# A change to a kernel

A Trainium2 kernel in Tile for eight cores. Each change is traced through the code before it is run; then its result is given, and at the end why.

## The inputs

From the reference program:

~~~python
kernel_name = 'mk_conv_preact_d2_conv_nchw256_4bc721'
~~~

The reference program's inputs, by name, type and shape, before any split over the cores:

~~~text
x: bfloat16 [8, 256, 64, 64]
L0_conv_w_qkv: bfloat16 [768, 256, 1, 1]
L0_conv_w_dw: bfloat16 [768, 1, 5, 5]
L0_conv_w_pw: bfloat16 [768, 8, 1, 1]
L0_conv_w_proj: bfloat16 [256, 512, 1, 1]
L1_conv_weight: bfloat16 [256, 256, 3, 3]
L1_conv_bias: bfloat16 [256]
~~~

## The kernel

This version passes the check below.

~~~python
import numpy as np
import ml_dtypes
import concourse.bass as bass
from concourse import mybir
from concourse.libnrt import PhysicalAddress
from concourse.replica_groups import get_dma_mask_from_physical, logical_to_physical_core_id
BF = mybir.dt.bfloat16
F16 = mybir.dt.float16
F32 = mybir.dt.float32
ALU = mybir.AluOpType
ACTF = mybir.ActivationFunctionType
E = mybir.EngineType
GN_EPS = 1e-5
ATT_EPS = 1e-15
POOLY = (2, 5)
def input_shard_spec():
    return {"x": (("core_a", "core_b", "hbm"), None, None, None)}
def _constants():
    p = np.arange(128)
    parts = []
    offs = {}
    def put(name, a):
        full = np.zeros((128, a.shape[1]), np.float32)
        full[: a.shape[0]] = a
        offs[name] = (sum(q.shape[1] for q in parts), a.shape[1])
        parts.append(full)
    put("ident", np.eye(128))
    gA = (p // 64) * 8 + p % 8
    put("mask1", (gA[:, None] == gA[None, :]).astype(np.float32))
    put("mask2", ((p[:, None] // 32 == p[None, :] // 32) & (p[:, None] % 4 == p[None, :] % 4)).astype(np.float32))
    put("sel2", (p[:, None] // 4 == np.arange(32)[None, :]).astype(np.float32))
    c64 = np.arange(64)
    put("selA", (c64[None, :] % 16 == gA[:, None]).astype(np.float32))
    put("selB", (c64[None, :] % 16 == p[:, None] // 8).astype(np.float32))
    for kind, g in enumerate((gA, p // 8)):
        for par in range(2):
            put(f"bc{kind}{par}", (p[:, None] % 32 == 16 * par + g[None, :]).astype(np.float32))
    q = np.arange(64)
    e = [((q[:, None] == q[None, :] // 8) & (q[None, :] % 8 == d)).astype(np.float32) for d in range(8)]
    s = [(q[:, None] == 8 * o + q[None, :] // 8).astype(np.float32) for o in range(8)]
    c2 = np.concatenate(e + s, 1).astype(ml_dtypes.bfloat16)
    cb = np.concatenate(parts, 1).astype(ml_dtypes.bfloat16)
    g8 = (p[:, None] // 8 == p[None, :] // 8).astype(np.float32) / 8
    s2 = (p[:, None] // 4 == np.arange(32)[None, :]).astype(np.float32)
    cf = np.concatenate([g8, s2], 1).astype(np.float32)
    return cb, offs, cf, c2
def kernel(tc, ins, outs):
    nc = tc.nc
    x, out = ins["x"], outs[0]
    wq_d, wd_d, wp_d = ins["L0_conv_w_qkv"], ins["L0_conv_w_dw"], ins["L0_conv_w_pw"]
    wj_d, w3_d, b3_d = ins["L0_conv_w_proj"], ins["L1_conv_weight"], ins["L1_conv_bias"]
    cb, offs, cf, c2 = _constants()
    cb_d = nc.inline_tensor(cb, name="cbf16")
    cf_d = nc.inline_tensor(cf, name="cf32")
    c2_d = nc.inline_tensor(c2, name="c2bf16")
    I32 = mybir.dt.int32
    alt = [0]
    def evac(o, i, relu=False, eng=None):
        if eng is None:
            alt[0] += 1
            eng = "v" if alt[0] % 2 else "s"
        if eng == "v":
            if relu:
                nc.vector.tensor_scalar(o, i, 0.0, None, ALU.max)
            else:
                nc.vector.tensor_copy(o, i)
        else:
            nc.scalar.activation(o, i, ACTF.Relu if relu else ACTF.Copy)
    keep = tc.sbuf_pool(name="keep", bufs=1)
    with keep as kp:
        CB = kp.tile([128, cb.shape[1]], BF, name="CB")
        CF = kp.tile([128, cf.shape[1]], F32, name="CF")
        xt = kp.tile([128, 2, 64, 64], BF, name="xt")
        W3 = kp.tile([128, 2, 9, 256], F16, name="W3")
        bias = kp.tile([128, 2], F32, name="bias")
        b16 = kp.tile([128, 2], BF, name="b16")
        WX = kp.tile([128, 4, 256], BF, name="WX")
        WPA = kp.tile([128, 2, 256], BF, name="WPA")
        WPB = kp.tile([128, 8, 256], BF, name="WPB")
        DEN = kp.tile([128, 4, 2, 32], BF, name="DEN")
        epsA = kp.tile([128, 1], F32, name="epsA")
        st1 = kp.tile([128, 2, 5, 6], F32, name="st1")
        sa1 = kp.tile([128, 2, 2], F32, name="sa1")
        mv1 = kp.tile([128, 2, 2], F32, name="mv1")
        st2 = kp.tile([128, 2, 2, 8], F32, name="st2")
        def C(name):
            o, w = offs[name]
            return CB[:, o:o + w]
        def xload(eng, kt, hf):
            eng.dma_start(out=xt[:, kt, hf * 16:(hf + 1) * 16, :], in_=x[0, kt * 128:(kt + 1) * 128, hf * 16:(hf + 1) * 16, :])
        for kt, hf in ((0, 0), (0, 3), (0, 2), (0, 1), (1, 0), (1, 3), (1, 2), (1, 1)):
            xload(nc.sync, kt, hf)
        nc.vector.memset(epsA[:], ATT_EPS)
        nc.gpsimd.memset(DEN[:], 0.0)
        G1 = CF[:, 0:128]
        G4K = kp.tile([128, 128], F32, name="G4K")[:]
        def group_norm_affine(ps, w, sums, tag, n):
            nc.tensor.matmul(ps, lhsT=w, rhs=sums, start=True, stop=True)
            sm = kp.tile([128, 12], F32, name=f"sm{tag}")
            t, v, y, nm = (sm[:, 2 * i:2 * i + n] for i in (2, 3, 4, 5))
            g = sm[:, 0:2 * n]
            nc.vector.tensor_copy(g, ps)
            nc.vector.tensor_tensor(t, g[:, 0:n], g[:, 0:n], ALU.mult)
            nc.vector.scalar_tensor_tensor(v, g[:, n:2 * n], GN_EPS, t, ALU.add, ALU.subtract)
            nc.vector.tensor_scalar(v, v, GN_EPS, None, ALU.max)
            nc.vector.tensor_scalar(y.bitcast(I32), v.bitcast(I32), 1, None, ALU.logical_shift_right)
            nc.vector.tensor_scalar(y.bitcast(I32), y.bitcast(I32), -1, 0x5F375A86, ALU.mult, ALU.add)
            for _ in range(2):
                nc.vector.tensor_tensor(t, y, y, ALU.mult)
                nc.vector.scalar_tensor_tensor(t, t, -0.5, v, ALU.mult, ALU.mult)
                nc.vector.scalar_tensor_tensor(y, t, 1.5, y, ALU.add, ALU.mult)
            return g[:, 0:n], y, nm
        cwp = tc.sbuf_pool(name="cw", bufs=1, side="right")
        cw = cwp.__enter__()
        with tc.sbuf_pool(name="ph1", bufs=1) as p1, tc.sbuf_pool(name="big", bufs=10) as bg, \
                tc.psum_pool(name="ps", bufs=1) as pp:
            def pa(name):
                return pp.tile([128, 2, 512], F32, name=name, tag="pa", bufs=2)
            def pb(name, dt=F32):
                return pp.tile([128, 512 if dt == F32 else 1024], dt, name=name, tag="pb", bufs=4)
            def big(name, shape, dt=BF):
                return bg.tile(shape, dt, name=name, tag="big")
            WqT = cw.tile([128, 2, 6, 128], BF, name="WqT")
            WT = cw.tile([128, 48, 5, 8, 4], BF, name="WT")
            D = [cw.tile([128, 8, 8, 68], BF, name=f"D{i}") for i in range(4)]
            w3n = p1.tile([128, 256, 9], BF, name="w3n")
            dwT = cw.tile([128, 48, 5, 4], BF, name="dwT")
            pwT = cw.tile([128, 48, 8], BF, name="pwT")
            S = {}
            blocks = [(0, 0), (0, 1), (1, 0), (2, 0), (1, 1), (2, 1)]
            for b in blocks:
                S[b] = big(f"S{b[0]}{b[1]}", [128, 8, 8, 68])
            X = big("X", [128, 4386])
            Y = big("Y", [128, 4386])
            wqn = X[:, 0:1536].rearrange("p (t i) -> p t i", t=6)
            dw8 = X[0:8, 1536:3936].rearrange("p (s g e) -> p s g e", s=3, g=32)
            wjb = Y[:, 0:2048].rearrange("p (t f r) -> p t f r", t=2, r=4)
            CB2 = Y[0:64, 2048:3072].rearrange("p (t f) -> p t f", f=64)
            pwn = Y[0:32, 3072:3264]
            pT = Y[0:64, 3264:3360].rearrange("p (s g) -> p s g", s=3)
            wjn = Y[:, 3360:4384].rearrange("p (t f) -> p t f", t=2)
            Q = {}
            def midx(s, h):
                return s * 2 + h
            nc.gpsimd.dma_start(out=CB[:, 0:128], in_=cb_d[:, 0:128])
            nc.gpsimd.dma_start(out=CF[:], in_=cf_d[:, :])
            nc.sync.dma_start(out=wqn, in_=wq_d[:, :, 0, 0].rearrange("(t p) i -> p t i", p=128))
            nc.sync.dma_start(out=pwn, in_=wp_d[:, :, 0, 0].rearrange("(g f) c -> g (f c)", f=24))
            nc.sync.dma_start(out=CB2, in_=c2_d[:, :].rearrange("p (t f) -> p t f", f=64))
            dw5 = wd_d[:, 0, :, :].rearrange("(g s c) a b -> s c g (a b)", s=3, c=8)
            for s in range(3):
                nc.sync.dma_start(out=dw8[:, s], in_=dw5[s])
            nc.sync.dma_start(out=CB[:, 128:], in_=cb_d[:, 128:])
            nc.sync.dma_start(out=wjn, in_=wj_d[:, :, 0, 0].rearrange("(t p) f -> p t f", p=128))
            nc.sync.dma_start(out=b16[:], in_=b3_d[:].rearrange("(t p) -> p t", p=128))
            w3v = w3_d[:].rearrange("(t p) i a b -> t p (i a b)", p=128)
            nc.sync.dma_start(out=w3n[:].rearrange("p i a -> p (i a)"), in_=w3v[0])
            for b in blocks:
                v = S[b][:].rearrange("p r k x -> p (r k) x")
                nc.gpsimd.memset(v[:, :, 0:2], 0.0)
                nc.gpsimd.memset(v[:, :, 66:68], 0.0)
            for i, t in enumerate(D):
                nc.gpsimd.memset(t[:, :, 7 * (i % 2), :], 0.0)
            sink = p1.tile([128, 1536], BF, name="sink")[:]
            nc.gpsimd.tensor_scalar(G4K, G1, 1.0 / 4096, None, ALU.mult)
            order = tc.manual_schedule(engines={E.Activation, E.DVE, E.PE, E.SP})
            order.__enter__()
            nc.scalar.activation(sink[:, 0:1], epsA[:], ACTF.Ln)
            for kt in range(2):
                xin = xt[:, kt, 40:64, :].rearrange("p a b -> p (a b)")
                nc.scalar.activation(sink[:], xin, ACTF.Copy, scale=1.0 / 4096, accum_out=sa1[:, 0, kt:kt + 1])
                nc.scalar.activation(sink[:], xin, ACTF.Square, scale=1.0 / 64, accum_out=sa1[:, 1, kt:kt + 1])
            for (kt, c) in ((0, 0), (0, 1), (0, 2), (0, 3), (0, 4), (1, 0), (1, 1), (1, 4), (1, 2), (1, 3)):
                nc.vector.bn_stats(st1[:, kt, c, :], xt[:, kt, c * 8:(c + 1) * 8, :].rearrange("p a b -> p (a b)"))
                if (kt, c) == (1, 2):
                    nc.vector.bn_aggr(mv1[:, :, 0], st1[:, 0].rearrange("p a b -> p (a b)"))
            nc.vector.bn_aggr(mv1[:, :, 1], st1[:, 1].rearrange("p a b -> p (a b)"))
            msq = kp.tile([128, 2], F32, name="msq")
            nc.vector.tensor_tensor(msq[:], mv1[:, 0, :], mv1[:, 0, :], ALU.mult)
            nc.vector.tensor_tensor(mv1[:, 1, :], mv1[:, 1, :], msq[:], ALU.add)
            sums1 = kp.tile([128, 4], F32, name="sums1")
            nc.vector.scalar_tensor_tensor(sums1[:], mv1[:].rearrange("p a k -> p (a k)"), 5.0 / 8, sa1[:].rearrange("p a k -> p (a k)"), ALU.mult, ALU.add)
            ps1 = pb("gnps")
            mu, rs, nm = group_norm_affine(ps1[:, 0:4], G1, sums1[:], "1", 2)
            xn = [big(f"xn{kt}", [128, 8, 8, 64]) for kt in range(2)]
            for rp in range(4):
                for kt in range(2):
                    xv = xt[:, kt].rearrange("p (k r) x -> p k (r x)", r=8)[:, :, rp * 128:(rp + 1) * 128]
                    nc.vector.tensor_scalar(xn[kt][:].rearrange("p k r x -> p k (r x)")[:, :, rp * 128:(rp + 1) * 128], xv, mu[:, kt:kt + 1], rs[:, kt:kt + 1], ALU.subtract, ALU.mult)
            for kt in range(2):
                t = pb("tq", BF)
                for ti in range(6):
                    nc.tensor.transpose(t[:, ti * 128:(ti + 1) * 128], wqn[:, ti, kt * 128:(kt + 1) * 128], C("ident"))
                v = t[:, 0:768].rearrange("p (g q s c) -> p s g c q", g=4, q=8, s=3)
                w = WqT[:, kt].rearrange("p m (g c q) -> p (m g) c q", g=2, c=8)
                for s in range(3):
                    evac(w[:, s * 4:s * 4 + 4], v[:, s], eng="s")
            def qkv(s, h, eng=None):
                m = midx(s, h)
                for rp in range(4):
                    if rp % 2 == 0:
                        t2 = pa("qk")
                        ts = [t2[:, 0, :], t2[:, 1, :]]
                    else:
                        ts = [pb("qk")[:] for r2 in range(2)]
                    for r2 in range(2):
                        for kt in range(2):
                            nc.tensor.matmul(ts[r2].rearrange("p (k x) -> p k x", k=8), lhsT=WqT[:, kt, m, :], rhs=xn[kt][:, :, 2 * rp + r2, :], start=(kt == 0), stop=(kt == 1))
                    if rp % 2 == 0:
                        evac(S[s, h][:, 2 * rp:2 * rp + 2, :, 2:66].rearrange("p r k x -> p (r k) x"), t2[:].rearrange("p r (k x) -> p (r k) x", k=8), eng=eng)
                    else:
                        for r2 in range(2):
                            evac(S[s, h][:, 2 * rp + r2, :, 2:66], ts[r2].rearrange("p (k x) -> p k x", k=8), eng=eng if r2 == 0 else None)
            qkv(0, 0, "s")
            t = pb("tpt", BF)
            for s in range(3):
                nc.tensor.transpose(t[0:64, s * 32:s * 32 + 32], pwn[:, s * 64:s * 64 + 64], C("ident")[0:32, 0:32])
            evac(pT.rearrange("p s g -> p (s g)"), t[0:64, 0:96], eng="s")
            t = pb("tpw")
            for o in range(8):
                for gp in range(2):
                    nc.tensor.matmul(t[gp * 64:gp * 64 + 64, o * 48:o * 48 + 48].rearrange("p (m q) -> p m q", q=8), lhsT=CB2[:, 8 + o, :], rhs=pT.rearrange("p s (h g q) -> p g (s h) q", h=2, g=2)[:, gp], start=True, stop=True)
            evac(pwT[:].rearrange("p i o -> p o i"), t[:, 0:384].rearrange("p (o i) -> p o i", o=8), eng="s")
            dwv = dw8.rearrange("p s (h g q) (a b) -> p g (s h) q a b", h=2, g=2, a=5)
            for ry in range(4):
                t = pb("tdw")
                for gp in range(2):
                    for dy in range(5):
                        nc.tensor.matmul(t[gp * 64:gp * 64 + 64, 0:240].rearrange("p (m q x) -> p m q x", m=6, q=8), lhsT=CB2[0:8, ry + dy, :], rhs=dwv[:, gp, :, :, dy, :], start=(dy == 0), stop=(dy == 4))
                evac(dwT[:, :, :, ry], t[:, 0:240].rearrange("p (i x) -> p i x", i=48), eng="s")
            for m0_ in (0, 16, 32):
                for dx in range(5):
                    nc.gpsimd.tensor_tensor(WT[:, m0_:m0_ + 16, dx, :, :], dwT[:, m0_:m0_ + 16, dx, None, :].to_broadcast([128, 16, 8, 4]), pwT[:, m0_:m0_ + 16, :, None].to_broadcast([128, 16, 8, 4]), ALU.mult)
            dq = [0]
            def relayout(s, h, pool=POOLY):
                ds = []
                sv = S[s, h][:].rearrange("p r k x -> p r (k x)")
                for cp in range(2):
                    d = D[dq[0] % 4]
                    dq[0] += 1
                    dv = d[:].rearrange("(i y) g k x -> y i g (k x)", y=8)
                    for yy in range(8):
                        eng = nc.gpsimd if yy in pool else nc.sync
                        if cp == 0:
                            src = sv[:, (yy - 2) % 8]
                            if yy >= 2:
                                eng.dma_start(out=dv[yy], in_=src)
                            else:
                                eng.dma_start(out=dv[yy][:, :, 68:544], in_=src[:, 0:476])
                        else:
                            src = sv[:, (yy + 2) % 8]
                            if yy < 6:
                                eng.dma_start(out=dv[yy], in_=src)
                            else:
                                eng.dma_start(out=dv[yy][:, :, 0:476], in_=src[:, 68:544])
                    ds.append(d)
                return ds
            DD = {}
            DD[0, 0] = relayout(0, 0, ())
            qkv(0, 1)
            DD[0, 1] = relayout(0, 1, ())
            qkv(1, 0)
            qkv(2, 0)
            order.__exit__(None, None, None)
            order = tc.manual_schedule(engines={E.PE, E.SP})
            order.__enter__()
            def proj_weights():
                for ot in range(2):
                    nc.gpsimd.tensor_copy(wjb[:, ot], wjn[:, ot, 256:512][:, :, None].to_broadcast([128, 256, 4]))
                for h in range(2):
                    t = pb("tj", BF)
                    for ot in range(2):
                        src = wjn[:, ot, h * 128:(h + 1) * 128].rearrange("p (g q e) -> p g e q", g=2, q=8)
                        wja = cw.tile([128, 2, 8, 8], BF, name="wja", bufs=2)
                        nc.gpsimd.tensor_copy(wja[:], src)
                        nc.tensor.transpose(t[:, ot * 128:(ot + 1) * 128], wja[:].rearrange("p g a b -> p (g a b)"), C("ident"))
                    evac(WPA[:, h, :], t[:, 0:256], eng="s")
                    yield
                for b2 in range(4):
                    t = pb("tj2", BF)
                    for b in range(2):
                        blk = 2 * b2 + b
                        h, gqh, gp = blk // 4, (blk // 2) % 2, blk % 2
                        for ot in range(2):
                            c0 = (16 * h + gp * 8 + gqh * 4) * 8
                            nc.tensor.transpose(t[:, (b * 2 + ot) * 128:(b * 2 + ot + 1) * 128], wjb[:, ot, c0:c0 + 32, :].rearrange("p a b -> p (a b)"), C("ident"))
                    evac(WPB[:, 2 * b2:2 * b2 + 2, :].rearrange("p b f -> p (b f)"), t[:, 0:512], eng="s")
                    yield
            A = {}
            def conv5(s, h, last=False):
                m = midx(s, h)
                a = big(f"A{s}{h}", [128, 4, 2, 512])
                A[s, h] = a
                for n in range(4):
                    cp, gqh = (n % 2, n // 2) if last else (n // 2, n % 2)
                    d = DD[s, h][cp]
                    if True:
                        t = pa("c5")
                        for dx in range(5):
                            for j in range(4):
                                for gp in range(2):
                                    nc.tensor.matmul(
                                        t[32 * j:32 * j + 32, gp, :].rearrange("p (k x) -> p k x", k=8),
                                        lhsT=WT[gp * 64:gp * 64 + 64, m * 8 + gqh * 4 + j, dx, :, :].rearrange("p o r -> p (o r)"),
                                        rhs=d[gp * 64:gp * 64 + 64, gqh * 4 + j, :, dx:dx + 64],
                                        start=(dx == 0), stop=(dx == 4))
                        evac(a[:, gqh * 2:gqh * 2 + 2, cp, :], t[:], relu=(s == 0))
                    yield
            def transposed(res, name, src_fn, relu, ones, n):
                w = 129 if ones else 128
                kt_ = big(name, [128, n, w])
                res.append(kt_)
                if ones:
                    nc.gpsimd.memset(kt_[:, :, 128:129], 1.0)
                for c0 in range(0, n, 8):
                    cn = min(8, n - c0)
                    t = pb("tt", BF)
                    for c in range(cn):
                        nc.tensor.transpose(t[:, c * 128:(c + 1) * 128], src_fn(c0 + c), C("ident"))
                    evac(kt_[:, c0:c0 + cn, 0:128], t[:, 0:cn * 128].rearrange("p (c f) -> p c f", f=128), relu=relu)
                    yield
            kcs = p1.tile([128, 16], F32, name="kcs")
            fold_bd = [p1.tile([128, 128], BF, name=f"bd{i}") for i in range(2)]
            fold_t1 = [p1.tile([128, 128], BF, name=f"t1{i}") for i in range(2)]
            def den_weights(i, sel, kc):
                for par in range(2):
                    nc.vector.tensor_scalar(DEN[:, i, par, 16 * par:16 * par + 16], C(sel)[:, 0:16], kc, None, ALU.mult)
            def attn_plain(h):
                def src(s):
                    v = S[s, h][:].rearrange("p r k x -> p (r k x)")
                    return lambda c: v[:, 128 * c:128 * c + 128]
                res = []
                yield from transposed(res, f"kT{h}", src(1), True, False, 34)
                yield from transposed(res, f"vT{h}", src(2), False, True, 34)
                kT, vT = res
                acc = pb("acc")
                for c in range(34):
                    nc.tensor.matmul(acc[:, 0:129], lhsT=kT[:, c, :], rhs=vT[:, c, 0:129], start=(c == 0), stop=(c == 33))
                bd, t1 = fold_bd[h], fold_t1[h]
                nc.vector.tensor_tensor(bd[:], acc[:, 0:128], C("mask1"), ALU.mult)
                kc = kcs[:, h:h + 1]
                nc.vector.tensor_copy(kc, acc[:, 128:129])
                den_weights(h, "selA", kc)
                yield
                t = pb("ft")
                nc.tensor.matmul(t[:, 0:128], lhsT=bd[:], rhs=C("ident"), start=True, stop=True)
                nc.scalar.activation(t1[:], t[:, 0:128], ACTF.Copy)
                yield
                t = pb("fw")
                nc.tensor.matmul(t[:, 0:256], lhsT=t1[:], rhs=WPA[:, h, :], start=True, stop=True)
                nc.scalar.activation(WX[:, h, :], t[:, 0:256], ACTF.Copy)
                yield
            AT = {}
            def agg_src(s, h):
                v = A[s, h][:].rearrange("p b c f -> p b (c f)")
                return lambda i: v[:, i // 8, (i % 8) * 128:(i % 8) * 128 + 128]
            def agg_k(h):
                AT[h] = []
                yield from transposed(AT[h], f"kTa{h}", agg_src(1, h), True, False, 32)
            def agg_v(h):
                yield from transposed(AT[h], f"vTa{h}", agg_src(2, h), False, True, 32)
            def agg_fold(h):
                kT, vT = AT[h]
                kq = pb("kq")
                bd = p1.tile([128, 4, 128], BF, name="bda", bufs=1)
                kc = kcs[:, 2 + h * 4:6 + h * 4]
                for b2 in range(2):
                    acc = pb("acc").rearrange("p (b f) -> p b f", b=2)
                    for b in range(2):
                        for c in range(8):
                            i = (2 * b2 + b) * 8 + c
                            nc.tensor.matmul(acc[:, b, 0:129], lhsT=kT[:, i, :], rhs=vT[:, i, 0:129], start=(c == 0), stop=(c == 7))
                    nc.vector.tensor_copy(kc[:, 2 * b2:2 * b2 + 2], acc[:, :, 128])
                    nc.vector.tensor_tensor(bd[:, 2 * b2:2 * b2 + 2], acc[:, :, 0:128], C("mask2")[:, None, :].to_broadcast([128, 2, 128]), ALU.mult)
                    yield
                for blk in range(4):
                    nc.tensor.matmul(kq[blk * 32:blk * 32 + 32, 0:1], lhsT=CF[:, 128:160], rhs=kc[:, blk:blk + 1], start=True, stop=True)
                t = pb("ft")
                for blk in range(4):
                    nc.tensor.matmul(t[:, blk * 32:blk * 32 + 32], lhsT=bd[:, blk], rhs=C("sel2"), start=True, stop=True)
                t1 = fold_t1[h]
                kd = kcs[:, 10 + h:11 + h]
                nc.vector.tensor_copy(kd, kq[:, 0:1])
                den_weights(2 + h, "selB", kd)
                nc.scalar.activation(t1[:], t[:, 0:128], ACTF.Copy)
                yield
                t = pb("fw")
                for blk in range(4):
                    nc.tensor.matmul(t[blk * 32:blk * 32 + 32, 0:256], lhsT=t1[:, blk * 32:blk * 32 + 32], rhs=WPB[:, h * 4 + blk, :], start=True, stop=True)
                nc.scalar.activation(WX[:, 2 + h, :], t[:, 0:256], ACTF.Copy)
                yield
            def q_back(h):
                Q[h] = big(f"Q{h}", [128, 8, 512])
                v = A[0, h][:].rearrange("(q y) b c f -> y b q c f", y=4)
                for blk in range(4):
                    for ry in range(4):
                        dst = Q[h][blk * 32:blk * 32 + 32, :, :].rearrange("p (c y) f -> y p c f", c=2)[ry]
                        (nc.sync if ry % 2 else nc.gpsimd).dma_start(out=dst, in_=v[ry, blk])
            def w3_prep(ot):
                for kt in range(2):
                    for t0, tn in ((0, 5), (5, 4)):
                        t = pb("t3", BF)
                        for tp in range(tn):
                            nc.tensor.transpose(t[:, tp * 128:(tp + 1) * 128], w3n[:, kt * 128:(kt + 1) * 128, t0 + tp], C("ident"))
                        nc.vector.tensor_scalar(W3[:, kt, t0:t0 + tn, ot * 128:(ot + 1) * 128], t[:, 0:tn * 128].rearrange("p (c f) -> p c f", f=128), 65504.0, -65504.0, ALU.min, ALU.max)
                        yield
            def attn_out_weights(i):
                h, kind = i % 2, i // 2
                q = [S[0, h][:, r, :, 2:66] if kind == 0 else Q[h][:, r, :].rearrange("p (k x) -> p k x", k=8) for r in range(8)]
                den = pb("den")
                for par in range(2):
                    for ct in range(4):
                        nc.tensor.matmul(den[32 * ct:32 * ct + 32, :].rearrange("p (k x) -> p k x", k=8), lhsT=DEN[:, i, par, :], rhs=q[2 * ct + par], start=(par == 0), stop=(par == 1))
                lnt = p1.tile([128, 512], F32, name="lnt", bufs=1)
                rec = p1.tile([128, 512], BF, name="rec", bufs=2)
                nc.scalar.activation(lnt[:], den[:], ACTF.Ln, bias=epsA[:, 0:1])
                nc.scalar.activation(rec[:], lnt[:], ACTF.Exp, scale=-1.0)
                if i == 2:
                    nc.scalar.activation(sink[:, 0:1], rec[:, 0:1], ACTF.Ln, bias=epsA[:, 0:1])
                yield
                yield
                yield
                for n, (par, ct) in enumerate((par, ct) for par in range(2) for ct in range(4)):
                    r = 2 * ct + par
                    t = pb("bc")
                    nc.tensor.matmul(t[:], lhsT=C(f"bc{kind}{par}")[32 * ct:32 * ct + 32], rhs=rec[32 * ct:32 * ct + 32, :], start=True, stop=True)
                    if ct % 2 or (i == 3 and ct == 2):
                        c = p1.tile([128, 512], BF, name="bcs", bufs=2)
                        nc.scalar.activation(c[:], t[:], ACTF.Copy)
                        nc.vector.tensor_tensor(q[r], c[:].rearrange("p (k x) -> p k x", k=8), q[r], ALU.mult)
                    else:
                        nc.vector.tensor_tensor(q[r], t[:].rearrange("p (k x) -> p k x", k=8), q[r], ALU.mult)
                    if n % 4 == 3 or (i < 3 and n % 2):
                        yield
            def relu_q(h):
                v = S[0, h][:].rearrange("p r k x -> p (r k x)")
                nc.vector.tensor_scalar(v, v, 0.0, None, ALU.max)
            def run(*gens):
                gens = list(gens)
                while gens:
                    gens = [g for g in gens if next(g, 0) != 0]
            def chain(*gens):
                for g in gens:
                    yield from g
            def some(g, n):
                for _ in range(n):
                    if next(g, 0) == 0:
                        return
                    yield
            qkv(1, 1)
            qkv(2, 1)
            run(conv5(0, 0), proj_weights())
            DD[1, 0] = relayout(1, 0)
            q_back(0)
            pl0 = attn_plain(0)
            run(conv5(0, 1), pl0)
            DD[2, 0] = relayout(2, 0)
            q_back(1)
            relu_q(0)
            pl1 = attn_plain(1)
            w30 = w3_prep(0)
            run(some(pl1, 5), w30)
            nc.sync.dma_start(out=w3n[:].rearrange("p i a -> p (i a)"), in_=w3v[1])
            ao0 = attn_out_weights(0)
            run(conv5(1, 0), some(pl1, 4), some(ao0, 4))
            DD[1, 1] = relayout(1, 1)
            run(conv5(2, 0), chain(pl1, agg_k(0)), ao0)
            DD[2, 1] = relayout(2, 1)
            relu_q(1)
            ao1 = attn_out_weights(1)
            run(agg_v(0), some(ao1, 1))
            run(conv5(1, 1), agg_fold(0), ao1)
            run(conv5(2, 1, last=True), agg_k(1), attn_out_weights(2))
            cwp.__exit__(None, None, None)
            xpp = tc.sbuf_pool(name="xpp", bufs=1, side="right", reuse_waits="tile")
            xp = xpp.__enter__().tile([128, 2, 66, 68], F16, name="xp")
            for kt in range(2):
                nc.gpsimd.memset(xp[:, kt, 0, :], 0.0)
                nc.gpsimd.memset(xp[:, kt, 65, :], 0.0)
                nc.gpsimd.memset(xp[:, kt, 1:65, 0:2], 0.0)
                nc.gpsimd.memset(xp[:, kt, 1:65, 66:68], 0.0)
            run(agg_v(1))
            w31 = w3_prep(1)
            run(agg_fold(1), some(w31, 2))
            rhs = [[S[0, 0][:, r, :, 2:66], S[0, 1][:, r, :, 2:66], Q[0][:, r, :], Q[1][:, r, :]] for r in range(8)]
            aow3 = attn_out_weights(3)
            PJ = {}
            def proj_mm(r, ot, i):
                if i == 0:
                    n = rows.index(r)
                    if n >= 4:
                        PJ[r, ot] = pb("pj")[:]
                    else:
                        if n % 2 == 0:
                            PJ[ot] = pa("pj")
                        PJ[r, ot] = PJ[ot][:, n % 2, :]
                t = PJ[r, ot]
                nc.tensor.matmul(t.rearrange("p (k x) -> p k x", k=8) if i < 2 else t, lhsT=WX[:, i, ot * 128:(ot + 1) * 128], rhs=rhs[r][i], start=(i == 0), stop=(i == 3))
            def proj_out(r, ot):
                t = PJ[r, ot]
                xv = xt[:, ot].rearrange("p (k r) x -> p r k x", r=8)[:, r]
                nc.vector.scalar_tensor_tensor(xv, t.rearrange("p (k x) -> p k x", k=8), 1.0, xv, ALU.mult, ALU.add, accum_out=st2[:, 0, ot, r:r + 1])
                nc.scalar.activation(sink[:, 0:512].rearrange("p (k x) -> p k x", k=8), xv, ACTF.Square, accum_out=st2[:, 1, ot, r:r + 1])
            def proj(r, ot):
                for i in range(4):
                    proj_mm(r, ot, i)
                proj_out(r, ot)
            fin = []
            def norm2(kt, ps2=None):
                sums2 = kp.tile([128, 2], F32, name=f"sums2{kt}")
                nc.vector.tensor_reduce(sums2[:], st2[:, :, kt, :], mybir.AxisListType.X, ALU.add)
                ps2 = pb("gnps2") if ps2 is None else ps2
                mu, rs, nm = group_norm_affine(ps2[:, 0:2], G4K, sums2[:], f"2{kt}", 1)
                def dve(r0, r1):
                    nc.vector.tensor_scalar(xp[:, kt, 1 + r0:1 + r1, 2:66], xt[:, kt, r0:r1, :], mu, rs, ALU.subtract, ALU.mult)
                dve(0, 9)
                dve(9, 17)
                def rest():
                    nc.vector.scalar_tensor_tensor(nm, mu, -1.0, rs, ALU.mult, ALU.mult)
                    dve(17, 33)
                    for r0, r1 in ((33, 49), (49, 64)):
                        nc.scalar.activation(xp[:, kt, 1 + r0:1 + r1, 2:66], xt[:, kt, r0:r1, :], ACTF.Identity, scale=rs, bias=nm)
                fin.append(rest)
            rows = (0, 2, 4, 6, 1, 3, 5, 7)
            def first_parts():
                for r in rows[:4]:
                    for i in range(3):
                        proj_mm(r, 0, i)
                    yield
            run(aow3, first_parts(), w31)
            for r in rows[:4]:
                proj_mm(r, 0, 3)
                proj_out(r, 0)
            for r in rows[4:]:
                proj(r, 0)
            order.__exit__(None, None, None)
            order = tc.manual_schedule(engines={E.PE, E.DVE})
            order.__enter__()
            for r in rows[:3]:
                for i in range(4):
                    proj_mm(r, 1, i)
            norm2(0)
            for r in rows[3:]:
                for i in range(4):
                    proj_mm(r, 1, i)
                proj_out(rows[rows.index(r) - 3], 1)
            for r in rows[5:]:
                proj_out(r, 1)
            fin[0]()
        with tc.sbuf_pool(name="ph2", bufs=1, reuse_waits="tile") as p2, tc.psum_pool(name="ps2", bufs=1, reuse_waits="tile") as pp:
            rc = p2.tile([128, 7, 8, 2, 512], BF, name="rc")
            ost = p2.tile([128, 8, 2, 512], BF, name="ost")
            units = [(c, 0, 2) for c in range(7)] + [(7, 0, 1), (7, 1, 2)]
            T = {}
            gn3 = pp.tile([128, 512], F32, name="gnps3")
            C3 = [pp.tile([128, 2, 512], F32, name=f"c3{i}") for i in range(3)]
            def conv3(u, kt):
                c, o0, o1 = units[u]
                if kt == 0:
                    T[u] = C3[(5 - u) % 3]
                for ot in range(o0, o1):
                    for tp in range(9):
                        dy, dx = tp // 3, tp % 3
                        nc.tensor.matmul(T[u][:, ot, :].rearrange("p (a b) -> p a b", a=8), lhsT=W3[:, kt, tp, ot * 128:(ot + 1) * 128], rhs=xp[:, kt, 8 * c + dy:8 * c + dy + 8, 1 + dx:65 + dx], start=(kt == 0 and tp == 0), stop=(kt == 1 and tp == 8))
            conv3(0, 0)
            norm2(1, gn3)
            fin[1]()
            conv3(1, 0)
            conv3(0, 1)
            order.__exit__(None, None, None)
            nc.vector.tensor_copy(bias[:], b16[:])
            with tc.collective(replica_groups=[list(range(8))], shared_outs=[rc[:]], sems=len(units)) as cc:
                for u, (c, o0, o1) in enumerate(units):
                    if u > 1:
                        conv3(u, 0)
                    if u > 0:
                        conv3(u, 1)
                    t = T[u]
                    q16 = p2.tile([128, 2, 512], F16, name="q16", bufs=2)
                    for ot in range(o0, o1):
                        nc.vector.tensor_scalar(q16[:, ot], t[:, ot], 65504.0, -65504.0, ALU.min, ALU.max)
                        nc.vector.scalar_tensor_tensor(ost[:, c, ot, :], q16[:, ot, :], bias[:, ot:ot + 1], xt[:, ot, 8 * c:8 * c + 8, :].rearrange("p a b -> p (a b)"), ALU.add, ALU.add)
                    for arm in tc.SwitchCoreId([E.Pool, E.SP]):
                        rank = arm.logical % 8
                        base = arm.logical - rank
                        if rank == 0:
                            if u == 0:
                                cc.wait_entry_barrier(synchronizes=[rc[:]])
                            tot = 0
                            for r in range(1, 8):
                                tp_ = logical_to_physical_core_id(base + r)
                                tot += bin(get_dma_mask_from_physical(tp_, arm.pa.phys)).count("1")
                            for ot in range(o0, o1):
                                nc.sync.dma_start(out=out[0, ot * 128:(ot + 1) * 128, 8 * c:8 * c + 8, :].rearrange("p a b -> p (a b)"), in_=ost[:, c, ot, :])
                            cc.wait_inc(cc.sems[u], tot, acquire=[rc[:, :, c, o0:o1]])
                            for ot in range(o0, o1):
                                nc.sync.dma_start(out=out[1:8, ot * 128:(ot + 1) * 128, 8 * c:8 * c + 8, :].rearrange("r p a b -> p r (a b)"), in_=rc[:, :, c, ot, :])
                        else:
                            tp_ = logical_to_physical_core_id(base)
                            pa_ = PhysicalAddress.from_phys(tp_, node_id=arm.pa.node_id)
                            mask = get_dma_mask_from_physical(arm.pa.phys, pa_.phys)
                            cc.remote_dma(rc[:, rank - 1, c, o0:o1], ost[:, c, o0:o1], remote_sem=cc.sems[u], pid=pa_.pnc, routing_id=pa_.rid, dma_engine_mask=mask)
        xpp.__exit__(None, None, None)
~~~

## The check

Each version is built for the chip and then run in the instruction-level simulator with its race detector on. The run must end, and the outputs must be finite and agree with the reference within bounds. A version can fail by a data race, a semaphore race, a deadlock, NaN or inf, wrong values, a read of memory that it has not written, or a refusal by the build. The simulator fills memory that was never written with NaN and refuses most reads of bytes that still belong to an earlier tile. Tile gives a tile its slot at its first write; tiles of one tag take their slots in the order in which the code first writes them, while other ready work may be reordered; a deadlock over slots is found when the kernel is built.

## Change 1, to the kernel above

~~~diff
--- before.py
+++ after.py
@@ -71,7 +71,7 @@
         CB = kp.tile([128, cb.shape[1]], BF, name="CB")
         CF = kp.tile([128, cf.shape[1]], F32, name="CF")
         xt = kp.tile([128, 2, 64, 64], BF, name="xt")
-        W3 = kp.tile([128, 2, 9, 256], F16, name="W3")
+        U3 = kp.tile([128, 2, 3, 4, 256], F16, name="U3")
         bias = kp.tile([128, 2], F32, name="bias")
         b16 = kp.tile([128, 2], BF, name="b16")
         WX = kp.tile([128, 4, 256], BF, name="WX")
@@ -398,12 +398,22 @@
                         (nc.sync if ry % 2 else nc.gpsimd).dma_start(out=dst, in_=v[ry, blk])
             def w3_prep(ot):
                 for kt in range(2):
+                    raw = p1.tile([128, 3, 3, 128], F16, name="w3r", bufs=1)
+                    h32 = p1.tile([128, 3, 128], F32, name="w3h", bufs=1)
+                    rv = raw[:].rearrange("p a b f -> p (a b) f")
                     for t0, tn in ((0, 5), (5, 4)):
                         t = pb("t3", BF)
                         for tp in range(tn):
                             nc.tensor.transpose(t[:, tp * 128:(tp + 1) * 128], w3n[:, kt * 128:(kt + 1) * 128, t0 + tp], C("ident"))
-                        nc.vector.tensor_scalar(W3[:, kt, t0:t0 + tn, ot * 128:(ot + 1) * 128], t[:, 0:tn * 128].rearrange("p (c f) -> p c f", f=128), 65504.0, -65504.0, ALU.min, ALU.max)
+                        nc.vector.tensor_scalar(rv[:, t0:t0 + tn, :], t[:, 0:tn * 128].rearrange("p (c f) -> p c f", f=128), 65504.0, -65504.0, ALU.min, ALU.max)
                         yield
+                    u = U3[:, kt, :, :, ot * 128:(ot + 1) * 128]
+                    nc.gpsimd.tensor_tensor(h32[:], raw[:, :, 0, :], raw[:, :, 2, :], ALU.add)
+                    nc.gpsimd.tensor_scalar(raw[:, :, 1, :], raw[:, :, 1, :], 0.25, None, ALU.mult)
+                    nc.gpsimd.tensor_scalar(u[:, :, 0, :], raw[:, :, 0, :], 0.5, None, ALU.mult)
+                    nc.gpsimd.tensor_scalar(u[:, :, 1, :], raw[:, :, 2, :], 0.5, None, ALU.mult)
+                    nc.vector.scalar_tensor_tensor(u[:, :, 2, :], h32[:], 0.25, raw[:, :, 1, :], ALU.mult, ALU.add)
+                    nc.vector.scalar_tensor_tensor(u[:, :, 3, :], h32[:], 0.25, raw[:, :, 1, :], ALU.mult, ALU.subtract)
             def attn_out_weights(i):
                 h, kind = i % 2, i // 2
                 q = [S[0, h][:, r, :, 2:66] if kind == 0 else Q[h][:, r, :].rearrange("p (k x) -> p k x", k=8) for r in range(8)]
@@ -469,19 +479,21 @@
             relu_q(1)
             ao1 = attn_out_weights(1)
             run(agg_v(0), some(ao1, 1))
-            run(conv5(1, 1), agg_fold(0), ao1)
+            run(conv5(1, 1), agg_fold(0), ao1, w3_prep(1))
             run(conv5(2, 1, last=True), agg_k(1), attn_out_weights(2))
             cwp.__exit__(None, None, None)
             xpp = tc.sbuf_pool(name="xpp", bufs=1, side="right", reuse_waits="tile")
-            xp = xpp.__enter__().tile([128, 2, 66, 68], F16, name="xp")
+            xq = xpp.__enter__()
+            V = xq.tile([128, 2, 4, 66, 32], F16, name="V")
+            EO = [xq.tile([128, 16, 2, 35], F16, name=f"EO{i}") for i in range(3)]
             for kt in range(2):
-                nc.gpsimd.memset(xp[:, kt, 0, :], 0.0)
-                nc.gpsimd.memset(xp[:, kt, 65, :], 0.0)
-                nc.gpsimd.memset(xp[:, kt, 1:65, 0:2], 0.0)
-                nc.gpsimd.memset(xp[:, kt, 1:65, 66:68], 0.0)
+                nc.gpsimd.memset(V[:, kt, :, 0, :], 0.0)
+                nc.gpsimd.memset(V[:, kt, :, 65, :], 0.0)
+            for t in EO:
+                nc.gpsimd.memset(t[:, :, 0, 33:34], 0.0)
+                nc.gpsimd.memset(t[:, :, 1, 0:1], 0.0)
             run(agg_v(1))
-            w31 = w3_prep(1)
-            run(agg_fold(1), some(w31, 2))
+            run(agg_fold(1))
             rhs = [[S[0, 0][:, r, :, 2:66], S[0, 1][:, r, :, 2:66], Q[0][:, r, :], Q[1][:, r, :]] for r in range(8)]
             aow3 = attn_out_weights(3)
             PJ = {}
@@ -506,20 +518,31 @@
                     proj_mm(r, ot, i)
                 proj_out(r, ot)
             fin = []
+            eon = [0]
             def norm2(kt, ps2=None):
                 sums2 = kp.tile([128, 2], F32, name=f"sums2{kt}")
                 nc.vector.tensor_reduce(sums2[:], st2[:, :, kt, :], mybir.AxisListType.X, ALU.add)
                 ps2 = pb("gnps2") if ps2 is None else ps2
                 mu, rs, nm = group_norm_affine(ps2[:, 0:2], G4K, sums2[:], f"2{kt}", 1)
-                def dve(r0, r1):
-                    nc.vector.tensor_scalar(xp[:, kt, 1 + r0:1 + r1, 2:66], xt[:, kt, r0:r1, :], mu, rs, ALU.subtract, ALU.mult)
-                dve(0, 9)
-                dve(9, 17)
-                def rest():
-                    nc.vector.scalar_tensor_tensor(nm, mu, -1.0, rs, ALU.mult, ALU.mult)
-                    dve(17, 33)
-                    for r0, r1 in ((33, 49), (49, 64)):
-                        nc.scalar.activation(xp[:, kt, 1 + r0:1 + r1, 2:66], xt[:, kt, r0:r1, :], ACTF.Identity, scale=rs, bias=nm)
+                nc.vector.scalar_tensor_tensor(nm, mu, -1.0, rs, ALU.mult, ALU.mult)
+                def rows_in(r0, r1, act):
+                    eo = EO[eon[0] % 3][:, 0:r1 - r0]
+                    eon[0] += 1
+                    xv = xt[:, kt, r0:r1, :].rearrange("p a (j two) -> p a two j", two=2)
+                    if act:
+                        nc.scalar.activation(eo[:, :, :, 1:33], xv, ACTF.Identity, scale=rs, bias=nm)
+                    else:
+                        nc.vector.tensor_scalar(eo[:, :, :, 1:33], xv, mu, rs, ALU.subtract, ALU.mult)
+                    e0, e1, o0, o1 = eo[:, :, 1, 0:32], eo[:, :, 1, 1:33], eo[:, :, 0, 1:33], eo[:, :, 0, 2:34]
+                    v = V[:, kt, :, 1 + r0:1 + r1, :]
+                    nc.vector.tensor_tensor(v[:, 0], e0, e1, ALU.subtract)
+                    (nc.gpsimd if act else nc.vector).tensor_tensor(v[:, 1], o1, o0, ALU.subtract)
+                    nc.vector.tensor_tensor(v[:, 2], o0, e1, ALU.add)
+                    nc.vector.tensor_tensor(v[:, 3], e1, o0, ALU.subtract)
+                rows_in(0, 9, False)
+                def rest(*rng):
+                    for r0, r1 in rng:
+                        rows_in(r0, r1, True)
                 fin.append(rest)
             rows = (0, 2, 4, 6, 1, 3, 5, 7)
             def first_parts():
@@ -527,7 +550,7 @@
                     for i in range(3):
                         proj_mm(r, 0, i)
                     yield
-            run(aow3, first_parts(), w31)
+            run(aow3, first_parts())
             for r in rows[:4]:
                 proj_mm(r, 0, 3)
                 proj_out(r, 0)
@@ -546,40 +569,52 @@
                 proj_out(rows[rows.index(r) - 3], 1)
             for r in rows[5:]:
                 proj_out(r, 1)
-            fin[0]()
         with tc.sbuf_pool(name="ph2", bufs=1, reuse_waits="tile") as p2, tc.psum_pool(name="ps2", bufs=1, reuse_waits="tile") as pp:
             rc = p2.tile([128, 7, 8, 2, 512], BF, name="rc")
-            ost = p2.tile([128, 8, 2, 512], BF, name="ost")
-            units = [(c, 0, 2) for c in range(7)] + [(7, 0, 1), (7, 1, 2)]
+            units = [(c, ot) for c in range(8) for ot in range(2)]
             T = {}
             gn3 = pp.tile([128, 512], F32, name="gnps3")
-            C3 = [pp.tile([128, 2, 512], F32, name=f"c3{i}") for i in range(3)]
+            C3 = [pp.tile([128, 4, 256], F32, name=f"c3{i}") for i in range(3)]
             def conv3(u, kt):
-                c, o0, o1 = units[u]
+                c, ot = units[u]
                 if kt == 0:
                     T[u] = C3[(5 - u) % 3]
-                for ot in range(o0, o1):
-                    for tp in range(9):
-                        dy, dx = tp // 3, tp % 3
-                        nc.tensor.matmul(T[u][:, ot, :].rearrange("p (a b) -> p a b", a=8), lhsT=W3[:, kt, tp, ot * 128:(ot + 1) * 128], rhs=xp[:, kt, 8 * c + dy:8 * c + dy + 8, 1 + dx:65 + dx], start=(kt == 0 and tp == 0), stop=(kt == 1 and tp == 8))
+                for k in range(4):
+                    for dy in range(3):
+                        nc.tensor.matmul(T[u][:, k, :], lhsT=U3[:, kt, dy, k, ot * 128:(ot + 1) * 128], rhs=V[:, kt, k, 8 * c + dy:8 * c + dy + 8, :].rearrange("p a j -> p (a j)"), start=(kt == 0 and dy == 0 and k % 2 == 0), stop=(kt == 1 and dy == 2 and k % 2 == 1))
+            def conv3_out(u):
+                c, ot = units[u]
+                m = T[u]
+                ab = p2.tile([128, 2, 256], F32, name="ab", bufs=2)
+                nc.scalar.activation(ab[:], m[:, 2:4, :], ACTF.Copy, scale=2.0)
+                sd = p2.tile([128, 2, 256], F32, name="sd", bufs=2)
+                eng = nc.vector if u == 15 else nc.gpsimd
+                eng.tensor_tensor(sd[:, 0, :], ab[:, 0, :], ab[:, 1, :], ALU.add)
+                eng.tensor_tensor(sd[:, 1, :], ab[:, 0, :], ab[:, 1, :], ALU.subtract)
+                y = p2.tile([128, 2, 256], F16, name="y16", bufs=2)
+                nc.vector.scalar_tensor_tensor(y[:], m[:, 0:2, :], 2.0, sd[:], ALU.mult, ALU.add)
+                nc.vector.tensor_scalar(y[:], y[:], 65504.0, -65504.0, ALU.min, ALU.max)
+                o = p2.tile([128, 512], BF, name="ost", bufs=4)
+                xv = xt[:, ot, 8 * c:8 * c + 8, :].rearrange("p a b -> p (a b)").rearrange("p (q two) -> p two q", two=2)
+                nc.vector.scalar_tensor_tensor(o[:].rearrange("p (q two) -> p two q", two=2), y[:], bias[:, ot:ot + 1], xv, ALU.add, ALU.add)
+                return o
+            fin[0]((9, 17))
             conv3(0, 0)
             norm2(1, gn3)
-            fin[1]()
+            fin[1]((9, 17))
             conv3(1, 0)
-            conv3(0, 1)
+            conv3(2, 0)
             order.__exit__(None, None, None)
             nc.vector.tensor_copy(bias[:], b16[:])
+            for rng in ((17, 33), (33, 49), (49, 64)):
+                for f in fin:
+                    f(rng)
             with tc.collective(replica_groups=[list(range(8))], shared_outs=[rc[:]], sems=len(units)) as cc:
-                for u, (c, o0, o1) in enumerate(units):
-                    if u > 1:
+                for u, (c, ot) in enumerate(units):
+                    if u > 2:
                         conv3(u, 0)
-                    if u > 0:
-                        conv3(u, 1)
-                    t = T[u]
-                    q16 = p2.tile([128, 2, 512], F16, name="q16", bufs=2)
-                    for ot in range(o0, o1):
-                        nc.vector.tensor_scalar(q16[:, ot], t[:, ot], 65504.0, -65504.0, ALU.min, ALU.max)
-                        nc.vector.scalar_tensor_tensor(ost[:, c, ot, :], q16[:, ot, :], bias[:, ot:ot + 1], xt[:, ot, 8 * c:8 * c + 8, :].rearrange("p a b -> p (a b)"), ALU.add, ALU.add)
+                    conv3(u, 1)
+                    o = conv3_out(u)
                     for arm in tc.SwitchCoreId([E.Pool, E.SP]):
                         rank = arm.logical % 8
                         base = arm.logical - rank
@@ -590,14 +625,12 @@
                             for r in range(1, 8):
                                 tp_ = logical_to_physical_core_id(base + r)
                                 tot += bin(get_dma_mask_from_physical(tp_, arm.pa.phys)).count("1")
-                            for ot in range(o0, o1):
-                                nc.sync.dma_start(out=out[0, ot * 128:(ot + 1) * 128, 8 * c:8 * c + 8, :].rearrange("p a b -> p (a b)"), in_=ost[:, c, ot, :])
-                            cc.wait_inc(cc.sems[u], tot, acquire=[rc[:, :, c, o0:o1]])
-                            for ot in range(o0, o1):
-                                nc.sync.dma_start(out=out[1:8, ot * 128:(ot + 1) * 128, 8 * c:8 * c + 8, :].rearrange("r p a b -> p r (a b)"), in_=rc[:, :, c, ot, :])
+                            nc.sync.dma_start(out=out[0, ot * 128:(ot + 1) * 128, 8 * c:8 * c + 8, :].rearrange("p a b -> p (a b)"), in_=o[:])
+                            cc.wait_inc(cc.sems[u], tot, acquire=[rc[:, :, c, ot]])
+                            nc.sync.dma_start(out=out[1:8, ot * 128:(ot + 1) * 128, 8 * c:8 * c + 8, :].rearrange("r p a b -> p r (a b)"), in_=rc[:, :, c, ot, :])
                         else:
                             tp_ = logical_to_physical_core_id(base)
                             pa_ = PhysicalAddress.from_phys(tp_, node_id=arm.pa.node_id)
                             mask = get_dma_mask_from_physical(arm.pa.phys, pa_.phys)
-                            cc.remote_dma(rc[:, rank - 1, c, o0:o1], ost[:, c, o0:o1], remote_sem=cc.sems[u], pid=pa_.pnc, routing_id=pa_.rid, dma_engine_mask=mask)
+                            cc.remote_dma(rc[:, rank - 1, c, ot], o[:], remote_sem=cc.sems[u], pid=pa_.pnc, routing_id=pa_.rid, dma_engine_mask=mask)
         xpp.__exit__(None, None, None)
~~~

### Trace

1. Hunks in order.
- `W3` becomes `U3` [128,2,3,4,256] F16.
- `w3_prep` gains tiles `w3r` and `w3h` (bufs=1), four Pool operations and two DVE operations.
- `w3_prep(1)` moves beside `conv5(1, 1)`.
- `xp` becomes `V` and three `EO` tiles, with new memsets.
- `norm2` gets `rows_in` and `rest(*rng)`.
- Units become 16 pairs (c, ot). `C3` is viewed as [128,4,256], and `conv3_out` adds `ab`, `sd`, `y16`, `ost` (bufs 2, 2, 2, 4).
- Collective semaphores go from 9 to 16, and the DMAs carry one `ot` each.

2. Is the transform right? In `EO`, index `two`=0 holds even columns at 1+j and index 1 odd columns. With d0..d3 = x[2j-1..2j+2]: `e0`=d0, `e1`=d2, `o0`=d1, `o1`=d3. So V0=d0-d2, V1=d3-d1, V2=d1+d2, V3=d2-d1. The weights are g0/2, g2/2, (g0+g2+g1)/4 and (g0+g2-g1)/4. After `scale=2.0`, a+b+2·m0 is the even output and a-b+2·m1 the odd one: a-b gives d1·g0+d2·g1+d1·g2, and adding (d3-d1)g2 leaves d1g0+d2g1+d3g2. Both are correct.

3. Are the edges written? Column -1 is `t[:, :, 1, 0:1]`, column 64 is `t[:, :, 0, 33:34]`; both are zeroed. Reads reach index 33 at most, so index 34 is never read. `rows_in` writes only 1:33, so the zeros survive reuse. The 15-row call uses `0:15`, inside 16.

4. Are `V` rows ready? Unit c reads rows 8c to 8c+9. Unit 0 reads 0..9: row 0 by memset, 1..9 by `rows_in(0, 9, False)`. `conv3(2,0)` is c=1, rows 8..17, with 10..17 from `fin[0]((9, 17))`, issued earlier. c=7 reads 56..65: 50..64 from (49,64), 65 by memset. The later ranges (17,33), (33,49), (49,64) are traced before the loop, for both kt. Every row has a writer.

5. Does `U3` get all its bytes? `w3_prep` gives five then four taps to `rv`, filling `raw` 0..8. The arithmetic follows the last yield of each kt. `run` resumes generators until exhausted, so the kt=1 tail runs for both ot. `w3n` is reloaded after `run(some(pl1, 5), w30)` and before `w3_prep(1)`. The in-place 0.25 on `raw[:, :, 1, :]` precedes both DVE readers, and `h32` uses taps 0 and 2 only.

6. Do the PSUM bits survive four products in two banks? One k is 256·4 = 1 KiB, so k=0,1 share a bank and k=2,3 the next. `start` holds at kt=0, dy=0, k=0 or 2. For k=1 the first matmul has no start flag and finds clear bits. The Trainium skill's PSUM page states that such a matmul overwrites where the bit is clear and that a start clears the whole bank, allowing this idiom with disjoint columns. At kt=1 all four add. Could k=1 go ahead of k=0 in the freely scheduled part? Two TensorE accesses in one bank keep queue order under Tile's bank tracking, so the code's order of k holds.

7. PSUM reuse: `C3[(5 - u) % 3]` gives 2,1,0,2,... `conv3(3,0)` reuses C3[2] after `conv3_out(0)` is traced, so its readers are recorded. Units 0..2 have kt=0 done first; for u=0 `conv3(0,1)` comes inside the loop. ACT reads bank two of the pair, DVE bank one. Banks: 1 + 6 = 7 of 8.

8. Engine legality: Pool touches `raw`, `h32`, `u`, `EO`, `V`, `ab`, `sd`, all SBUF. The `y` operation has one PSUM input, `m`, with `sd` in SBUF. `ab` is a ScalarE read of PSUM. Each has at most three free dims. `nm` is now computed in `norm2` before any activation uses it.

9. Space in phase 1: `cw` is 3072+15360+34816+1920+768+512 = 56448; `big` 10·8800 = 88000; `p1` 15936+3840 = 19776; `keep` is added next as 40480. Total 204704 against about 208 KiB.

10. Space in phase 2, in bytes, small tiles padded to 32. `keep`: 2112+640+16384+12288 = 31424; `WX`, `WPA`, `WPB`, `DEN` 7680; `G4K` 512; small tiles 864; total 40480. Right side: `V` 33792 + `EO` 6720 = 40512. `p2`: `rc` 114688, `ab` 4096, `sd` 4096, `y16` 2048, `ost` 4096 = 129024. Sum 210016. The Trainium skill's SBUF page gives about 208 KiB usable, leaving about 2,800. It fits, narrowly. The right side at 40512 also lies inside the 56448 left by `cw`.

11. Slots and deadlock in the moved `w3_prep(1)`: `t3` tiles enter tag `pb` (4 slots) in PE order beside `acc`, `kq`, `ft`, `bc`. Each reader sits on DVE or ACT, unordered there, and depends on earlier PE work. `w3r` with one buffer waits on Pool and DVE readers that need no later PE instruction. No cycle appears. In the PE+DVE section, DVE waits for ACT's `EO` write, which needs `nm`, `rs`, `xt` and, where the `EO` tile is reused, DVE's earlier accesses to it; PE `conv3(0,0)` needs `rows_in(0, 9)`, earlier in DVE order. `norm2(1)` has its matmul after `conv3(0,0)`, also satisfiable.

12. Pool now also carries `sd` between switch arms. Rank 0 may sit in `cc.wait_inc(cc.sems[u], tot, ...)` while `sd` of u+1 waits. The senders need the entry barrier and their own compute, never rank 0's later units, so it ends. Each unit has its own semaphore and `tot` still counts mask bits for one DMA per sender. Are the destinations disjoint? `rc[:, rank - 1, c, ot]` has one writer and one `acquire`, so yes.

13. New hazard: `ost` was never reused; now unit 4 overwrites unit 0's slot while `cc.remote_dma(... o[:] ...)` may still read it. Tile releases a tile only after all recorded accessors, the remote DMA included. How `remote_dma` reports local source completion is left out; no printed line shows it missing.

14. Values: F16 transforms of normalised data stay small, and sums accumulate in F32. The added rounding is of the order of the old F16 operands.

15. Weighing: algebra, coverage, bits and slots close. The riskiest new access is the fourth-unit reuse of `ost` under a remote DMA, closed by `o = p2.tile(..., name="ost", bufs=4)` passing through Tile's release; next is the margin of about 2,800 bytes. The forecast is a pass, with a residual chance of a race there or a build refusal.

Verdict before the run: it passes the check (chance of passing: 73 in 100).

### Result

The version passed the check.

## Why change 1 passed

A near version read memory that it had not written, or went out of bounds:

~~~text
concourse.bass_interp.WorkerFailure: Worker process crashed during simulation: 1 (exit code 1), 2 (exit code 1), 3 (exit code 1), 4 (exit code 1), 5 (exit code 1), 6 (exit code 1), 7 (exit code 1), 8 (exit code 1)
Worker 1 raised RuntimeError: Attempt to read data for sbuf tensor V_2381 (id: 96) accessed memory that's potentially conflicting with
- WT_136 (line 124, id: 23)
(The other workers' errors are in this exception's `raised`, and on stderr.)
~~~

From that version to this one:

~~~diff
--- before.py
+++ after.py
@@ -599,12 +599,12 @@
                 nc.vector.scalar_tensor_tensor(o[:].rearrange("p (q two) -> p two q", two=2), y[:], bias[:, ot:ot + 1], xv, ALU.add, ALU.add)
                 return o
+            fin[0]((9, 17))
             conv3(0, 0)
             norm2(1, gn3)
+            fin[1]((9, 17))
             conv3(1, 0)
             conv3(2, 0)
             order.__exit__(None, None, None)
             nc.vector.tensor_copy(bias[:], b16[:])
-            for f in fin:
-                f((9, 17))
             for rng in ((17, 33), (33, 49), (49, 64)):
                 for f in fin:
~~~

The easiest place to break is the enlarged run of early first halves. `conv3(2, 0)` is traced before the loop, and `units[2]` is (1, 0), so c=1. Its slice `8 * c + dy:8 * c + dy + 8` over dy=0..2 covers `V` rows 8..17 for kt=0. `norm2(0)` supplies only rows 1..9 through `rows_in(0, 9, False)`. Units 0 and 1 are both c=0 and need only rows 0..9, so `conv3(2, 0)` is the first reader of rows 10..17.

In the passing version `fin[0]((9, 17))`, placed ahead of `conv3(0, 0)`, writes those rows first, and the reads depend on it.

The near version called `f((9, 17))` only after `conv3(2, 0)`. The read therefore had no earlier writer to depend on. `V` lies on the right side, where the closed `cw` pool held `WT`, which fits the message: reading `V_2381` conflicts with `WT_136`. The message does not name the reader, but the code leaves only `conv3(2, 0)`: nothing but `conv3` reads `V`, `conv3(0, 0)` and `conv3(1, 0)` stay within rows 0..9, and every other `conv3` comes after the writes.

The move of `fin[1]((9, 17))` is not needed for this: the first kt=1 read, `conv3(0, 1)`, is inside the loop, after the writes in either version. The rule, that most reads of bytes still belonging to an earlier tile are refused, comes from the check and the message; the row numbers come from the code.

On a chip. No chip run of this version is shown, and a pass in the simulator leaves that open.

The trace in hindsight. The forecast was right. Step 4 decided it: it put unit 2 at c=1, rows 8..17, with rows 10..17 from `fin[0]((9, 17))`. Step 15 nevertheless ranked `ost` reuse as the riskiest access.

Step 12 is false in "Rank 0 may sit in `cc.wait_inc": by default that call executes nothing and holds no engine. This core's later accesses to the `rc` slice in `acquire=` wait for the count.

Step 13's source completion of `remote_dma` and step 14's rounding estimate rested on guesses or left-out lines. The pass shows that neither of the two made this build fail in the simulator and that its tiles fit; it does not prove the claims themselves or the margin figure of about 2,800 bytes.

To carry over. When work is hoisted ahead of a loop, as `conv3(2, 0)` is here, map its unit to the rows it reads, halo included, and check that each row's writer stands earlier in the code.
